# Dense/sparse split of blocks in passes 2 and 3 (`ND` 22 to 24), with the one-hot overlay behind `idx` and `wD` resized to match

A Trainium2 kernel in raw Bass, reviewed for correctness before it was run.

## The reference

~~~python
import numpy as np
import jax
import jax.numpy as jnp
def _softmax(x, axis=-1):
    return jax.nn.softmax(x, axis=axis)
def _gelu(x):
    return jax.nn.gelu(x, approximate=True)
def _silu(x):
    return jax.nn.silu(x)
def _sigmoid(x):
    return jax.nn.sigmoid(x)
def _layernorm(x, axis=-1, eps=1e-05):
    m = jnp.mean(x, axis=axis, keepdims=True)
    v = jnp.var(x, axis=axis, keepdims=True)
    return (x - m) / jnp.sqrt(v + eps)
def _scatter_add(tgt, idx, src, axis=0):
    return tgt.at[idx].add(src)
def _segment_sum(src, seg, n):
    return jax.ops.segment_sum(src, seg, n)
kernel_name = 'mk_gnn_resnorm_d4_gnn_r16_0c8bf1'
def setup_inputs(seed: int=0):
    np.random.seed(seed)
    _w = jnp.asarray
    def _rec_inputs():
        import jax
        import jax.numpy as jnp
        _gk = jax.random.key(seed)
        x = -0.0003713 + 1 * jax.random.normal(jax.random.fold_in(_gk, 1), (6250, 256), jnp.float32)
        _s = jax.random.randint(jax.random.fold_in(_gk, 2), (50000,), 0, 6250, jnp.int32)
        _d = jax.random.randint(jax.random.fold_in(_gk, 3), (50000,), 0, 6250, jnp.int32)
        _loop = jnp.arange(6250, dtype=jnp.int32)
        src = jnp.concatenate([_s, _d, _loop])
        dst = jnp.concatenate([_d, _s, _loop])
        _o = jnp.argsort(dst, stable=True)
        src = src[_o]
        dst = dst[_o]
        edge_weight = jax.random.uniform(jax.random.fold_in(_gk, 12), (106250,), jnp.float32, 0.0, 0.999999)
        return (x, src, dst, edge_weight)
    x, src, dst, edge_weight = _rec_inputs()
    def _L0_gnn_setup():
        import jax, jax.numpy as jnp
        import numpy as np
        N, IN_CH, HEADS, OUT_CH, E = (3125, 256, 4, 64, 50000)
        key = jax.random.key(seed)
        k1, k2, k3, k4, k5 = jax.random.split(key, 5)
        x = jax.random.normal(k1, (N, IN_CH), dtype=jnp.float32)
        edge_index = jax.random.randint(k2, (2, E), 0, N, dtype=jnp.int64)
        bw = float(np.sqrt(6.0 / (IN_CH + HEADS * OUT_CH)))
        ba = float(np.sqrt(6.0 / (HEADS + OUT_CH)))
        weight = jax.random.uniform(k3, (IN_CH, HEADS * OUT_CH), jnp.float32, -bw, bw)
        attn_l = jax.random.uniform(k4, (HEADS, OUT_CH), jnp.float32, -ba, ba)
        attn_r = jax.random.uniform(k5, (HEADS, OUT_CH), jnp.float32, -ba, ba)
        return {'x': x, 'edge_index': edge_index, 'weight': weight, 'attn_l': attn_l, 'attn_r': attn_r}
    _L0_gnn_all = _L0_gnn_setup()
    _L0_gnn_in = {k: v for k, v in _L0_gnn_all.items() if k in ('weight', 'attn_l', 'attn_r')}
    del _L0_gnn_all
    def _L1_gnn_setup():
        import jax, jax.numpy as jnp
        import numpy as np
        N_NODES = 3125
        key = jax.random.key(seed)
        k1, k2, k3 = jax.random.split(key, 3)
        x = jax.random.normal(k1, (N_NODES, 256), dtype=jnp.float32)
        W = jax.random.normal(k2, (256, 256), dtype=jnp.float32) * (1.0 / np.sqrt(256))
        edge_index = jax.random.randint(k3, (2, 100000), 0, N_NODES, dtype=jnp.int64)
        return {'x': x, 'W': W, 'edge_index': edge_index}
    _L1_gnn_all = _L1_gnn_setup()
    _L1_gnn_in = {k: v for k, v in _L1_gnn_all.items() if k in ('W',)}
    del _L1_gnn_all
    def _L2_gnn_setup():
        import jax, jax.numpy as jnp
        import numpy as np
        N_NODES = 3125
        N_EDGES = 100000
        D = 256
        def gcn_layer(x, row, col, w, W, b, n):
            x = x @ W
            deg = jax.ops.segment_sum(w, col, num_segments=n)
            dinv = jnp.where(deg > 0, jax.lax.rsqrt(deg), jnp.zeros((), x.dtype))
            norm = dinv[row] * w * dinv[col]
            out = jax.ops.segment_sum(norm[:, None] * x[row], col, num_segments=n)
            return out + b
        key = jax.random.key(seed)
        ks = jax.random.split(key, 6)
        X = jax.random.normal(ks[0], (N_NODES, D), dtype=jnp.float32)
        edge_index = jax.random.randint(ks[1], (2, N_EDGES), 0, N_NODES, dtype=jnp.int64)
        edge_weight = jax.random.uniform(ks[2], (N_EDGES,), dtype=jnp.float32)
        scale = 1.0 / np.sqrt(D)
        W1 = jax.random.normal(ks[3], (D, D), dtype=jnp.float32) * scale
        b1 = jnp.zeros((D,), dtype=jnp.float32)
        W2 = jax.random.normal(ks[4], (D, D), dtype=jnp.float32) * scale
        b2 = jnp.zeros((D,), dtype=jnp.float32)
        return {'X': X, 'edge_index': edge_index, 'edge_weight': edge_weight, 'W1': W1, 'b1': b1, 'W2': W2, 'b2': b2}
    _L2_gnn_all = _L2_gnn_setup()
    _L2_gnn_in = {k: v for k, v in _L2_gnn_all.items() if k in ('W1', 'b1', 'W2', 'b2')}
    del _L2_gnn_all
    def _L3_gnn_setup():
        import jax, jax.numpy as jnp
        import numpy as np
        key = jax.random.key(seed)
        k1, k2, k3 = jax.random.split(key, 3)
        N, E, D_IN, D_OUT = (6250, 200000, 256, 256)
        x = jax.random.normal(k1, (N, D_IN), dtype=jnp.float32)
        W = jax.random.normal(k2, (D_OUT, D_IN), dtype=jnp.float32) * (1.0 / np.sqrt(D_IN))
        edge_index = jax.random.randint(k3, (2, E), 0, N, dtype=jnp.int32)
        return {'x': x, 'W': W, 'edge_index': edge_index}
    _L3_gnn_all = _L3_gnn_setup()
    _L3_gnn_in = {k: v for k, v in _L3_gnn_all.items() if k in ('W',)}
    del _L3_gnn_all
    return {'x': x, 'src': src, 'dst': dst, 'edge_weight': edge_weight, 'L0_gnn_weight': _L0_gnn_in['weight'], 'L0_gnn_attn_l': _L0_gnn_in['attn_l'], 'L0_gnn_attn_r': _L0_gnn_in['attn_r'], 'L1_gnn_W': _L1_gnn_in['W'], 'L2_gnn_W1': _L2_gnn_in['W1'], 'L2_gnn_b1': _L2_gnn_in['b1'], 'L2_gnn_W2': _L2_gnn_in['W2'], 'L2_gnn_b2': _L2_gnn_in['b2'], 'L3_gnn_W': _L3_gnn_in['W']}
def reference(x, src, dst, edge_weight, L0_gnn_weight, L0_gnn_attn_l, L0_gnn_attn_r, L1_gnn_W, L2_gnn_W1, L2_gnn_b1, L2_gnn_W2, L2_gnn_b2, L3_gnn_W):
    import jax
    import jax.numpy as jnp
    def _L0_gnn_ref(x, edge_index, weight, attn_l, attn_r):
        import jax, jax.numpy as jnp
        import numpy as np
        N, IN_CH, HEADS, OUT_CH, E = (3125, 256, 4, 64, 50000)
        heads, out_ch = attn_l.shape
        n = x.shape[0]
        xt = jnp.matmul(x, weight).reshape(-1, heads, out_ch)
        row, col = (edge_index[0], edge_index[1])
        alpha_l = jnp.einsum('ehd,hd->eh', xt[row], attn_l)
        alpha_r = jnp.einsum('ehd,hd->eh', xt[col], attn_r)
        alpha = jax.nn.softmax(jax.nn.leaky_relu(alpha_l + alpha_r, 0.01), axis=1)
        tmp = jnp.einsum('nh,nhd->nd', alpha[:n], xt[col[:n]])
        out = jnp.broadcast_to(tmp[:, None, :], (n, heads, out_ch))
        return out.reshape(n, heads * out_ch)
    def _L1_gnn_ref(x, W, edge_index):
        import jax, jax.numpy as jnp
        import numpy as np
        N_NODES = 3125
        N = x.shape[0]
        src, dst = (edge_index[0], edge_index[1])
        h = x @ W
        deg = jax.ops.segment_sum(jnp.ones_like(dst, dtype=h.dtype), dst, num_segments=N)
        deg_inv_sqrt = jnp.where(deg > 0, jax.lax.rsqrt(jnp.maximum(deg, 1)), 0.0)
        norm = deg_inv_sqrt[src] * deg_inv_sqrt[dst]
        msgs = h[src] * norm[:, None]
        out = jax.ops.segment_sum(msgs, dst, num_segments=N)
        return out
    def _L2_gnn_ref(X, edge_index, edge_weight, W1, b1, W2, b2):
        import jax, jax.numpy as jnp
        import numpy as np
        N_NODES = 3125
        N_EDGES = 100000
        D = 256
        def gcn_layer(x, row, col, w, W, b, n):
            x = x @ W
            deg = jax.ops.segment_sum(w, col, num_segments=n)
            dinv = jnp.where(deg > 0, jax.lax.rsqrt(deg), jnp.zeros((), x.dtype))
            norm = dinv[row] * w * dinv[col]
            out = jax.ops.segment_sum(norm[:, None] * x[row], col, num_segments=n)
            return out + b
        n = X.shape[0]
        loop = jnp.arange(n, dtype=edge_index.dtype)
        row = jnp.concatenate([edge_index[0], loop])
        col = jnp.concatenate([edge_index[1], loop])
        w = jnp.concatenate([edge_weight, jnp.ones((n,), X.dtype)])
        h = jax.nn.relu(gcn_layer(X, row, col, w, W1, b1, n))
        h = jax.nn.relu(gcn_layer(h, row, col, w, W2, b2, n))
        return h
    def _L3_gnn_ref(x, W, edge_index):
        import jax, jax.numpy as jnp
        import numpy as np
        N = x.shape[0]
        loops = jnp.arange(N, dtype=edge_index.dtype)
        src = jnp.concatenate([edge_index[0], loops])
        dst = jnp.concatenate([edge_index[1], loops])
        deg = jax.ops.segment_sum(jnp.ones_like(src, dtype=x.dtype), src, num_segments=N)
        deg_rsqrt = jax.lax.rsqrt(deg)
        vals = deg_rsqrt[src] * deg_rsqrt[dst]
        h = x @ W.T
        msgs = vals[:, None] * h[dst]
        out = jax.ops.segment_sum(msgs, src, num_segments=N)
        return out
    edge_index = jnp.stack([src, dst])
    x = _layernorm(x + _L0_gnn_ref(x, edge_index, L0_gnn_weight, L0_gnn_attn_l, L0_gnn_attn_r), axis=-1)
    x = _layernorm(x + _L1_gnn_ref(x, L1_gnn_W, edge_index), axis=-1)
    x = _layernorm(x + _L2_gnn_ref(x, edge_index, edge_weight, L2_gnn_W1, L2_gnn_b1, L2_gnn_W2, L2_gnn_b2), axis=-1)
    x = _layernorm(x + _L3_gnn_ref(x, L3_gnn_W, edge_index), axis=-1)
    return x
_drawn_inputs = setup_inputs
def setup_inputs(seed=0):
    import zlib
    import numpy as np
    out = dict(_drawn_inputs(seed))
    spreads = {'L2_gnn_b1': (0.0, 0.1), 'L2_gnn_b2': (0.0, 0.1)}
    factors = {}
    for name, (base, spread) in spreads.items():
        noise = np.random.default_rng([zlib.crc32(name.encode()), seed]).standard_normal(out[name].shape)
        drawn = base * np.exp(spread * noise) if base else spread * noise
        out[name] = jnp.asarray(drawn.astype(out[name].dtype))
    for name, factor in factors.items():
        out[name] = (out[name] * factor).astype(out[name].dtype)
    return out
~~~

## The kernel before

This version passed the check below.

Parts that the change does not touch are left out, as marked.

~~~python
from contextlib import ExitStack
import concourse.bass as bass
from concourse import mybir
F32 = mybir.dt.float32
F32R = mybir.dt.float32r
BF16 = mybir.dt.bfloat16
I32 = mybir.dt.int32
U32 = mybir.dt.uint32
ALU = mybir.AluOpType
ACT = mybir.ActivationFunctionType
AX = mybir.AxisListType
N, D, E = 6250, 256, 106250
P = 128
NBK = 49
LAST = N - (NBK - 1) * P
EC = 831
ETAIL = E - (P - 1) * EC
NC = 18
HC = NC // 2
SPAN = NC * P
NK = NBK * NC
NPR = 25
NPOS = NPR + 1
ND = {2: 22, 3: 22}
NB0 = {p: NBK - n for p, n in ND.items()}
DN0 = {2: 0, 3: ND[2] * 7, 4: (ND[2] + ND[3]) * 7}
NDW = max(ND.values())
NBW = NBK - NDW
D1 = [1, 4, 7, 10, 13, 16, 19, 22]
GB1 = [b for b in range(NBK) if b not in D1]
G1 = {b: n for n, b in enumerate(GB1)}
PW = {b: i for i, b in enumerate([*range(NBW, NBK), *D1])}
NC1 = 13
PERM, FIRST_PAIR, LAST_PAIR = 9, 6, 6
NM1, HOT_AHEAD = 7, 4
CB, NB = 2, 4
NBT = (NPOS + CB - 1) // CB
AHEAD, LEAD, SLACK = {2: 6, 3: 26}, {2: 42, 3: 49}, {2: 10, 3: 24}
TAIL = 2
EPS = 1e-5
NG, NM, NX = 7, 4, 4
GB = 13
GROUPS = [0, 7, 14, 21, 28, 35, 42, 46, 49]
NGRP = len(GROUPS) - 1
GROUP_OF = [sum(b >= g for g in GROUPS[1:]) for b in range(NBK)]
DB = 7
NDEG = (EC + 7) // 8
ROW_AT, WINDOW_AT, TURN_AT = 3, 8, (11, 12, 13)
DIGIT_AT = (20, 21, 22, 23, 24, 25, 26)
DEGREE_AT, ROOT_AT = 31, 32
EARLY_AT = ((7, 14, 18), (20, 32, 34), (33, 39, 44), (34, 44, None), (39, None, None))
AMONG = {28 + 10 * x // 7: x for x in range(14)}
NRAW, SCALE_AT = 5, 38
NSG, PB_ = 13, 7
M0, NMP = 18, 6
MERGED = range(M0, M0 + NMP)
MB0, MB1 = 2 * M0, 2 * (M0 + NMP)
KEPT = [m_ for m_ in range(NSG) if 2 * m_ not in MERGED]
NKEPT = len(KEPT)
NCOL, NOWN = 25, 4
TAIL4 = 8
NG4, NM4, NR4 = 7, 3, 3
SELF = NCOL + NOWN
CAST_PARTS = [(0, 3), (3, 5), (5, 7)]
KEYS_AT = 11
NAW, NR = 4, 3
RINGS, HOTS = {2: 5, 3: 7}, {2: 8, 3: 10}
ROWS_BEFORE, HOTS_BEFORE, SUMS_LATER = {2: 3, 3: 4}, {1: HOT_AHEAD, 2: 2, 3: 3}, {2: 3, 3: 4}
CLOSE_BY = 24
FILL_C = 1
SG = 3
TW = 4
TG = [range(c, min(c + TW, NC)) for c in range(0, NC, TW)]
HEAD = (0, 1, 2, 5, 6, 3, 4)
HEAD_BLOCKS = [PB_ * i + j for i in HEAD for j in range(PB_)]
HEAD_PARTS = [range(0, 4), range(4, PB_)]
NHEAD = 2 * len(HEAD)
class Lane:
    def __init__(self, e):
        self.e, self.past = e, {}
    def wait_ge(self, sem, value):
        if value > self.past.get(sem, 0):
            self.past[sem] = value
            self.e.wait_ge(sem, value)
def rows_of(b):
    return LAST if b == NBK - 1 else P
def group(g):
    return slice(GROUPS[g], GROUPS[g + 1])
def by_due(steps):
    return sorted(steps, key=lambda x: x[0])
def follow_first(groups, blocks_before):
    V_, S_, T_ = [], [], []
    pos = 0
    def put(*step):
        nonlocal pos
        V_.append((pos, step))
        pos += 1
        return pos - 1
    ready = [(0, b) for b in range(blocks_before)]
    groups = list(groups)
    def open_(g):
        for i in range(3):
            k = put("soft", g, i)
        S_.append((k + 1, ("exp", g)))
    open_(groups[0])
    for n, g in enumerate(groups):
        blocks = list(range(GROUPS[g], GROUPS[g + 1]))
        for i in range(3, 6):
            put("soft", g, i)
        stages = ("mul", "mix", "sum", "stat", "aggr")
        for s in range(len(blocks) + len(stages) - 1):
            for j in reversed(range(len(stages))):
                if 0 <= s - j < len(blocks):
                    put(stages[j], blocks[s - j])
        k = put("norm", g, 0)
        S_.append((k + 1, ("root", g)))
        if n + 1 < len(groups):
            open_(groups[n + 1])
        for i in range(1, 6):
            k = put("norm", g, i)
        for i, b in enumerate(blocks):
            S_.append((k + 1 + i, ("normalize", b)))
            if blocks_before > 0:
                ready.append((k + 2 + i, b))
    k = 0
    for at_, b in ready:
        k = max(at_, k)
        T_.extend([(k, ("turn", b)), (k + 5, ("multiply", b))])
        S_.extend([(k + 1, ("turned", b)), (k + 6, ("table", b))])
        k += 4
    return by_due(V_), by_due(S_), by_due(T_)
EARLY = len(EARLY_AT)
LATE = range(GROUPS[EARLY], NBK)
BEHIND = [g for g, at_ in enumerate(EARLY_AT) if at_[2] is None]
SHARED = list(range(GROUPS[BEHIND[0]], NBK))[1::2]
def follow_late():
    V_, S_, T_ = [], [], []
    pos = 0
    def put(*step):
        nonlocal pos
        V_.append((pos, step))
        pos += 1
        return pos - 1
    for i in range(3):
        k = put("soft", EARLY, i)
    S_.append((4, ("exp", EARLY)))
    for n, g in enumerate(BEHIND):
        if EARLY_AT[g][1] is None:
            S_.append((8, ("root", g)))
        S_ += [(9 + 18 * n + 3 * i, ("normalize", b)) for i, b in enumerate(range(GROUPS[g], GROUPS[g + 1])) if b not in SHARED]
    for i in range(3, 6):
        put("soft", EARLY, i)
    ready = [(0, b) for b in range(len(AMONG), LATE[0])]
    stages = ("mul", "mix", "sum", "stat", "aggr")
    waiting = []
    def norm(g):
        for i in range(1, 6):
            k = put("norm", g, i)
        for i, b in enumerate(range(GROUPS[g], GROUPS[g + 1])):
            if b not in SHARED:
                S_.append((k + 1 + i, ("normalize", b)))
            ready.append((k + 3 + i, b))
    for s in range(len(LATE) + len(stages) - 1):
        for j in reversed(range(len(stages))):
            if 0 <= s - j < len(LATE):
                b = LATE[s - j]
                put(stages[j], b)
                if stages[j] == "aggr" and b + 1 in GROUPS:
                    k = put("norm", GROUP_OF[b], 0)
                    S_.append((k + 1, ("root", GROUP_OF[b])))
                    waiting.append((s + 2, GROUP_OF[b]))
        while waiting and waiting[0][0] <= s:
            norm(waiting.pop(0)[1])
    put("tops", 0)
    for _, g in waiting:
        norm(g)
    k = 0
    for at_, b in ready:
        k = max(at_, k)
        T_.extend([(k, ("turn", b)), (k + 4, ("multiply", b))])
        S_.extend([(k + 1, ("turned", b)), (k + 5, ("table", b))])
        k += 3
    S_ += [(k + 3, ("build", "dup", 0)), (k + 6, ("build", "totals", 0)), (k + 9, ("build", "cells", 0))]
    T_ += [(k + 5, ("build", "totals", 0)), (k + 6, ("build", "rank", 0)), (k + 7, ("build", "rank2", 0))]
    T_ += [(k + 8, ("build", "permute", 0, c)) for c in range(NC)]
    return by_due(V_), by_due(S_), by_due(T_)
BUILD0 = [("tops", 1), ("cellhot", 0), ("pieces",), ("pick", 0), ("pick2", 0), ("pack", 0), ("full", 0), ("over", 0), ("less", 0), ("slots", 0), ("load", 0),
          *(("place", 0, c) for c in range(0, NC, SG))]
FIRST = [follow_first([g], 0) for g in range(EARLY)] + [follow_late()]
def first_early():
    out = [[] for _ in range(NBK)]
    for g, (e, r, n) in enumerate(EARLY_AT):
        if r is not None:
            out[r].append(("root", g))
        out[e].append(("exp", g))
        if n is not None:
            for i, b in enumerate(range(GROUPS[g], GROUPS[g + 1])):
                out[min(n + i, NBK - 1)].append(("normalize", b))
    for b in range(NRAW):
        out[SCALE_AT + b].append(("scale", b))
    return out
FIRST_EARLY = first_early()
# ... lines 203 to 222 left out
def dense_of(p, k):
    return min(ND[p] * NBK, LEAD[p] + k * (ND[p] * NBK - LEAD[p]) // (chunks_of(p) - SLACK[p]))
def early_units(p, k):
    return min(AHEAD[3], TAIL * max(0, k + 1 - (chunks_of(2) - SLACK[2]))) if p == 2 else 0
# ... lines 227 to 230 left out
BORDER = build_order()
# ... lines 232 to 235 left out
PACE = pace()
# ... lines 237 to 240 left out
COLUMNS = columns()
COLUMNS_AT = {ks[-1] - NG + 1: i for i, ks in enumerate(COLUMNS) if i > 1}
# ... lines 243 to 256 left out
ORDER = {0: list(range(NBK)), **{p: [b for _, b in complete(p)] for p in (1, 2, 3)}}
PLACE = {p: {b: i for i, b in enumerate(order)} for p, order in ORDER.items()}
def follow_pass(p):
    V_, S_, T_ = [], [], []
# ... lines 261 to 301 left out
FOLLOW = [None] + [follow_pass(p) for p in (1, 2, 3)]
# ... lines 303 to 319 left out
BATCHES = [(i, batch) for i, b in enumerate(BORDER) for batch in batches_of(b)]
BATCH = {(BATCHES[n_][0], j): (n_, q) for n_ in range(len(BATCHES)) for q, j in enumerate(BATCHES[n_][1])}
PAIRED = [(i, j) for i, b in enumerate(BORDER) for j in positions_of(b) if pair_at(b, j) not in MERGED]
# ... lines 323 to 331 left out
PAIR_COUNT = numbered((i, j) for i, j in PAIRED if ends_bank(BORDER[i], j) or (plain(BORDER[i]) and ends_batch(i, j)))
COUNT_COUNT, WEIGH_COUNT = (numbered((i, j) for i, b in enumerate(BORDER) if dense(b) for j in range(NPOS) if ends_bank(b, j) or ends_batch(i, j))
# ... lines 334 to 352 left out
def build_steps():
    V_, S_, T_ = [], [], []
# ... lines 355 to 397 left out
BUILD = build_steps()
def head_steps():
    V_, S_, T_ = [], [], []
    end = chunks_of(3)
    k0 = min(k for k in range(end) if dense_of(3, k) >= ND[3] * NBK) + 2
    there = {b: d + 1 for d, (kind, b) in FOLLOW[3][1] if kind == "table"}
    k = 0
# ... lines 405 to 411 left out
HEAD_STEPS = head_steps()
# ... lines 413 to 443 left out
def general(nc, ctx, a, out, XS, TAB, settled):
    sb = lambda n, s, d=F32: ctx.enter_context(nc.sbuf_tensor(n, s, d))
    GX, GA = sb("GX", [P, NBK, D]), sb("GA", [P, NBK, D])
# ... lines 447 to 463 left out
    GP = [ctx.enter_context(nc.psum_tensor(f"GP{i}", [P, 512], F32)) for i in range(8)]
    s_gv, s_gp, s_ga, s_gi, s_gd, s_gz, s_gq, s_gs, s_go = (
        ctx.enter_context(nc.semaphore(f"s_g_{n}")) for n in ("v", "p", "a", "i", "d", "z", "q", "s", "o"))
    s_gg = {q: ctx.enter_context(nc.semaphore(f"s_g_g{q}")) for q in (1, 2, 3, 4)}
# ... lines 468 to 590 left out
    def tensor(e):
# ... lines 592 to 618 left out
        for q in (1, 2, 3, 4):
            for b in range(NBK):
# ... lines 621 to 627 left out
                e.wait_ge(s_gv, at["xT", q, b])
                W_ = gWt if q == 4 else gW[q - 1]
                e.matmul(GP[6][:, 0:D], gxT[:, 0, :], W_[:, 0, :], start=True, stop=False)
                e.matmul(GP[6][:, 0:D], gxT[:, 1, :], W_[:, 1, :], start=False, stop=True).then_inc(s_gp, 1)
            sums(("sum", q), gG, D)
    def gpsimd(e):
        e.wait_ge(s_gv, at["begin"])
        e.iota(giota[:, :], [[1, GB * P]], base=0, channel_multiplier=0, allow_small_or_imprecise_dtypes=True).then_inc(s_gi, 1)
        e.iota(gpid[:, :], [[1, 1]], base=0, channel_multiplier=1, allow_small_or_imprecise_dtypes=True).then_inc(s_gi, 1)
        e.memset(gone[:, :], 1.0).then_inc(s_gq, 1)
        for q in (1, 2, 3, 4):
            e.wait_ge(s_gs, 16 * NBK * q)
            e.wait_ge(s_gz, 16 * 4)
            for g in range(len(groups)):
                base = at[("sum", q), g]
                with e.Fori(0, EC) as i:
                    e.wait_ge(s_gv, i * 4 + (base + 3))
                    e.wait_ge(s_gq, i + (gg0[q] + g * EC + 1))
                    e.tensor_tensor(gseen[:, :], gone[:, :], gone[:, :], ALU.mult).then_inc(s_gq, 1)
                    e.indirect_dma_start(gG[:, :], None, TAB[q],
                                         bass.IndirectOffsetOnAxis(ap=gic[:, 0:1], axis=0)).then_inc(s_gg[q], 16)
    def sync(e):
        def dma(dst, src, s_):
            e.dma_start(dst, src).then_inc(s_, 16)
        e.wait_ge(s_gv, at["begin"])
        for t_, n_ in ((gki[0], "dst"), (gki[1], "src"), (gw, "edge_weight")):
            dma(t_[0:112, :], a[n_][0:112 * EC].rearrange("(p c) -> p c", c=EC), s_gd)
            dma(t_[112:127, :], a[n_][112 * EC:127 * EC].rearrange("(p c) -> p c", c=EC), s_gd)
            dma(t_[127:128, 0:ETAIL], a[n_][127 * EC:E].rearrange("(p c) -> p c", p=1), s_gd)
        dma(GX[:, :, :].rearrange("p b d -> p (b d)"), XS, s_gd)
        for t_, n_ in zip(gW, ("L1_gnn_W", "L2_gnn_W1", "L2_gnn_W2", "L3_gnn_W")):
            dma(t_[:, :, :], a[n_].rearrange("(t p) d -> p t d", p=P), s_gd)
        for t_, n_ in zip(gb, ("L2_gnn_b1", "L2_gnn_b2")):
            dma(t_[:, :], a[n_].rearrange("(o d) -> o d", o=1).to_broadcast([P, D]), s_gd)
        for q in (1, 2, 3, 4):
            dma(TAB[q][0:1, :], gz[0:1, 0:D], s_gz)
        for q in (1, 2, 3, 4):
            for b in range(NBK):
                e.wait_ge(s_gv, at["tab", q, b])
                dma(TAB[q][1 + b * P:1 + b * P + rows_of(b), :], GA[0:rows_of(b), b, :], s_gs)
        for b in range(NBK):
            e.wait_ge(s_gv, at["norm", 4, b])
            dma(out[b * P:b * P + rows_of(b), :], GX[0:rows_of(b), b, :], s_go)
        e.wait_ge(s_go, NBK * 16)
    return vector, scalar, tensor, gpsimd, sync
def program(nc, a, out):
    dr = lambda n, s, d=F32: nc.dram_tensor(n, s, d, kind="Internal").ap()
    TAB = [None] + [dr(f"T{i}", (N + 1, D)) for i in range(1, 5)]
    XS = dr("XS", (P, NBK * D))
    AT = dr("AT", (NSG, P, NBK * 512), BF16)
    AT0 = dr("AT0", (P, NBK * 512))
    AW = dr("AW", (NDW, P, 2 * NPR * P))
    with ExitStack() as ctx:
        flag = ctx.enter_context(nc.sbuf_tensor("flag", [1, 1], I32))
        named = {}
        def sem(n):
            if n not in named:
                named[n] = ctx.enter_context(nc.semaphore(n))
            return named[n]
        def tiles(stack):
            return lambda n, s, d=F32: stack.enter_context(nc.sbuf_tensor(n, s, d))
        whole = ExitStack()
        sb = tiles(whole)
        X = sb("X", [P, NBK, D])
        st, mv = sb("st", [P, NBK, 6]), sb("mv", [P, NBK, 2])
        q2 = sb("q2", [P, NBK, 2])
        rq = [sb(f"rq{i}", [P, NBK, 2]) for i in range(5)]
        nmr, dk = sb("nmr", [P, NBK]), sb("dk", [P, NBK])
        d1, d2, d3 = (sb(f"d{i}", [P, NBK]) for i in range(3))
        rstd = rq[4]
        bank = [whole.enter_context(nc.psum_tensor(f"PS{i}", [P, 512], F32)) for i in range(8)]
        PA, PT, PH, PR, PC = bank[0:2], bank[2], bank[3], bank[4], bank[5]
        PB = [bank[6], bank[7]]
        half = lambda t_, i: t_[:, (i % 2) * D:(i % 2 + 1) * D]
        bank1 = lambda b: PT if b in D1 else PA[G1[b] % 2]
        turns = lambda i: (PT, PA[1])[i % 2] if i < 3 * NBK else bank1(ORDER[1][i - 3 * NBK]) if i < 4 * NBK else PT
        projected = lambda p, b: (PH, PA[0])[b % 2] if p == 1 else bank1(b) if p == 2 else PH
        last = ExitStack()
        sb = tiles(last)
        HH = sb("HH", [P, 2, NBK, D], F32R)
        cr = [sb(f"cr{i}", [P, PB_, 512], F32R) for i in range(2)]
        br = [sb(f"br{i}", [P, PB_, 512], BF16) for i in range(3)]
        last.close()
        passes = ExitStack()
        sb = tiles(passes)
        H = sb("H", [P, NBK, D])
        rows4 = ExitStack()
        sb = tiles(rows4)
        H4 = sb("H4", [P, NBK, D])
        aw = [sb(f"aw{i}", [P, 7, P]) for i in range(NAW)]
        rows4.close()
        early = ExitStack()
        sb = tiles(early)
        win = sb("win", [P, 3, HC * P], I32)
        fst, rowi = sb("fst", [P, 2], I32), sb("rowi", [P, 1], U32)
        fstf, row98, o98, part, thr = (sb(n_, [P, 1]) for n_ in ("fstf", "row98", "o98", "part", "thr"))
        irep16 = sb("irep16", [P, 16, 6], BF16)
        dhb = [sb(f"dhb{i}", [P, 3 * DB, 16, 6], BF16) for i in range(2)]
        dha = [sb(f"dha{i}", [P, 3 * DB, 8, 6], BF16) for i in range(2)]
        adig, bdig = sb("adig", [P, NBK, NC], BF16), sb("bdig", [P, NBK, NC], BF16)
        ti = sb("ti", [P, NBK, NC], I32)
        pick8 = sb("pick8", [P, 8, P])
        mask6 = sb("mask6", [P, 8, 6])
        m6 = sb("m6", [P, DB, 48])
        dsum = sb("dsum", [P, NBK, 8])
        W1 = sb("Wt0", [P, 2, D])
        al, alb = sb("al", [P, NBK, 4]), sb("alb", [P, NBK, 4])
        amx, asum = sb("amx", [P, NBK]), sb("asum", [P, NBK])
        srcN, dstN = sb("srcN", [P, NBK], U32), sb("dstN", [P, NBK], U32)
        cnt = sb("cnt", [P, 2 * NBK])
        off98, pi = sb("off98", [P, 1]), [sb(f"pi{i}", [P, 1], I32) for i in range(3)]
        st98, sti = sb("st98", [P, 1]), sb("sti", [P, 1], U32)
        degI, dkI = sb("degI", [P, NBK]), sb("dkI", [P, NBK])
        keyi = sb("keyi", [P, EC], I32)
        early.close()
        late = ExitStack()
        sb = tiles(late)
        first_rows_ = sb("first_rows_", [P, KEYS_AT, D])
        keyS = sb("keyS", [P, EC], I32)
        tS = [sb(f"tS{i}", [P, EC], I32) for i in range(2)]
        merging = sb("merging", [P, 1572])
        late.close()
        sb = tiles(passes)
        celltab = sb("celltab", [P, NPR, NPOS], BF16)
        iob, irepD = sb("iob", [P, D], BF16), sb("irepD", [P, P, CB], BF16)
        OH = [sb(f"OH{i}", [P, NC, NPOS], BF16) for i in range(2)]
        OT = [sb(f"OT{i}", [P, NC, NMP], BF16) for i in range(2)]
        OHP = sb("OHP", [P, NC, 5, NPOS], BF16)
        sel, slot0 = sb("sel", [P, NC, NPOS + NMP]), sb("slot0", [P, NC])
        celld = [sb(f"celld{i}", [P, NC, 2], BF16) for i in range(2)]
        topd = [sb(f"topd{i}", [P, NC, 2], BF16) for i in range(2)]
        payd = [sb(f"payd{i}", [P, NC, 5, 2], BF16) for i in range(2)]
        S = sb("S", [P, HC, P], BF16)
        soh = [sb(f"soh{i}", [P, CB, D], BF16) for i in range(NB)]
        doh = [sb(f"doh{i}", [P, P, CB], BF16) for i in range(NB)]
        atp = [sb(f"atp{i}", [P, 512], BF16) for i in range(4)]
        wdoh = [sb(f"wdoh{i}", [P, 3, P, CB], BF16) for i in range(NB)]
        awp = [sb(f"awp{i}", [P, 512]) for i in range(3)]
        atf = [sb(f"atf{i}", [P, 512]) for i in range(2)]
        cf = [sb(f"cf{i}", [P, 512]) for i in range(2)]
        cellsG = sb("cellsG", [P, 2, NMP, NBK + 1], BF16)
        ownG = sb("ownG", [P, 2, 2 * NMP, 2], BF16)
        pay2 = sb("pay2", [P, NBK, 2, NC], BF16)
        slots, most = sb("slots", [P, NC]), sb("most", [P, NC])
        slot2 = sb("slot2", [P, NC, 2], BF16)
        top, topA = sb("top", [P, NBK, NC], BF16), sb("topA", [P, NBK, NC], BF16)
        clb = [sb(f"clb{i}", [P, 5, NPOS], BF16) for i in range(2)]
        clf = [sb(f"clf{i}", [P, NPOS, 2], BF16) for i in range(2)]
        clw = [sb(f"clw{i}", [P, NPOS]) for i in range(2)]
        payw = sb("payw", [P, len(PW), 3, NC], BF16)
        cell = sb("cell", [P, NBK, NC], BF16)
        lowerb, onesb, identb = (sb(n_, [P, P], BF16) for n_ in ("lowerb", "onesb", "identb"))
        prefix = sb("prefix", [P, NC * NPOS], BF16)
        prefixT = sb("prefixT", [P, NC * NMP], BF16)
        celltop, owntop = sb("celltop", [P, NMP], BF16), sb("owntop", [P, 2 * NMP], BF16)
        counted = [sb(f"counted{i}", [P, len(TG) + 1], BF16) for i in range(2)]
        fill2 = sb("fill2", [P, FILL_C])
        M_more = [sb(f"M{i}", [P, P]) for i in range(NM, NM1)]
        behind_pieces = sb("behind_pieces", [P, 136])
        second = ExitStack()
        W2 = tiles(second)("Wt1", [P, 2, D])
        second.close()
        R3 = sb("R3", [P, 2 * D], F32R)
        Gs = sb("Gs", [P, NG, D + 1])
        G = [Gs[:, i, :] for i in range(NG)]
        onehots = ExitStack()
        M = [tiles(onehots)(f"M{i}", [P, P]) for i in range(NM)] + M_more
        onehots.close()
        Mr = [sb(f"Mr{i}", [P, P], F32R) for i in range(NM)]
        def hots_behind(name, dtype):
            edges = ExitStack()
            t_ = tiles(edges)(name, [P, NBK, NC], dtype)
            edges.close()
            sb(f"{name}_kept", [P, NBW, NC], dtype)
            Mr.extend([sb(f"Mr{len(Mr) + i}", [P, P], F32R) for i in range(3)])
            sb(f"{name}_rest", [P, 16])
            return t_
        idx = hots_behind("idx", U32)
        dlo = sb("dlo", [P, NBK, NC])
        wD = hots_behind("wD", F32)
        iot, ident, ones = sb("iot", [P, P]), sb("ident", [P, P]), sb("ones", [P, P])
        pid = sb("pid", [P, 1])
        base128 = sb("base128", [P, NBK])
        W0 = sb("W0", [P, 2, 264])
        W3 = sb("Wt2", [P, 2, D])
        staged = ExitStack()
        tst = tiles(staged)("tst", [P, 2, D])
        staged.close()
        R4 = sb("R4", [P, 2 * D], F32R)
        W4, W4r = W0, tst
        b1 = sb("bc0", [P, D])
        unused = lambda t_: t_[:, NBW:NBK, :].rearrange("p b c -> p (b c)")
        b2 = unused(dlo)[:, 0:D]
        hb = [sb(f"hb{i}", [P, D]) for i in range(3)]
        atl, atr, wtmp = hb
        xT = [sb(f"xT{i}", [P, 2, P]) for i in range(NX // 2)]
        R = [sb(f"R{i}", [P, 2 * D], F32R) for i in range(NR - 1)]
        turned2 = ExitStack()
        xT += [tiles(turned2)(f"xT{i}", [P, 2, P]) for i in range(NX // 2, NX)]
        turned2.close()
        R.append(sb(f"R{NR - 1}", [P, 2 * D], F32R))
        R += [R3, R4]
        fourth = ExitStack()
        sb = tiles(fourth)
        key4, idx4 = sb("key4", [P, NMP, 2, SELF + 1]), sb("idx4", [P, NMP, 2, NCOL + NOWN], U32)
        degrees_ = ExitStack()
        sb = tiles(degrees_)
        hi, lof = sb("hi", [P, EC], BF16), sb("lof", [P, EC], BF16)
        irep2 = sb("irep2", [P, P, 2], BF16)
        big = [sb(f"big{i}", [P, 8 * (P + NBK)], BF16) for i in range(2)]
        degrees_.close()
        third = ExitStack()
        R += [tiles(third)(f"R{i}", [P, 2 * D], F32R) for i in range(len(R), RINGS[3])]
        third.close()
        sb = tiles(fourth)
        G4 = sb("G4", [P, NG4, D])
        Mr4 = [sb(f"Mr4{i}", [P, P], F32R) for i in range(NM4)]
        iot4 = sb("iot4", [P, P])
        fourth.close()
        sb = tiles(passes)
        counts1 = sb("counts1", [P, NBK * P], BF16)
        wrest = counts1[:, :].bitcast(F32)[:, 0:len(PW) * NC].rearrange("p (b c) -> p b c", c=NC)
        xT0 = xT + [counts1[:, (8 + i) * 2 * D:(9 + i) * 2 * D].bitcast(F32).rearrange("p (t n) -> p t n", t=2) for i in range(NX0 - NX)]
        edges4, bad4 = sb("edges4", [P, 1]), sb("bad4", [P, 3])
        tot, bad, ok = sb("tot", [P, 1]), sb("bad", [P, 1]), sb("ok", [P, 3])
        rt = [sb(f"rt{i}", [P, NBK]) for i in range(4)]
        rs = rt
        degS = sb("degS", [P, NBK])
        nodes = win[:, 2, 0:2 * P].rearrange("p (i n) -> p i n", i=2)
        apart = ti[:, 0:NPOS, :].rearrange("p b c -> p (b c)")
        apartT = ti[:, NPOS:NPOS + NMP, :].rearrange("p b c -> p (b c)")
        turnsT = dhb[0][:, :, :, :].rearrange("p g t i -> p (g t i)").bitcast(I32)[:, NPOS * NC:(NPOS + NMP) * NC]
        TC, TR = NC * NMP, NPOS * NC + len(TG)
        turns_ = dhb[0][:, :, :, :].rearrange("p g t i -> p (g t i)").bitcast(I32)[:, 0:NPOS * NC]
        junk = win[:, 0, 0:EC].bitcast(BF16)[:, 0:EC]
        heads = lambda t_: t_.rearrange("p (h d) -> p h d", h=4)
        KD, KS = (win[0:2 * NBK, i, :] for i in range(2))
        KW = win[0:2 * NBK, 2, :].bitcast(F32)
        s_v = sem("s_v")
        at = {}
        s_io, s_tr, s_xt, s_pj, s_ev = sem("s_io"), sem("s_tr"), sem("s_xt"), sem("s_pj"), sem("s_ev")
        s_mm, s_nt, s_st, s_wn, s_tot = sem("s_mm"), sem("s_nt"), sem("s_st"), sem("s_wn"), sem("s_tot")
        s_rw, s_ng, s_tw = sem("s_rw"), sem("s_ng"), sem("s_tw")
        s_dg, s_ds, s_sqd, s_ex, s_sq, s_nm, s_hid = (sem(n_) for n_ in ("s_dg", "s_ds", "s_sqd", "s_ex", "s_sq", "s_nm", "s_hid"))
        s_rk, s_pm, s_ce, s_pc, s_ar = sem("s_rk"), sem("s_pm"), sem("s_ce"), sem("s_pc"), sem("s_ar")
        s_tc, s_te, s_ct, s_du = (sem(n_) for n_ in ("s_tc", "s_te", "s_ct", "s_du"))
        s_cc, s_kc, s_cf, s_u1 = (sem(n_) for n_ in ("s_cc", "s_kc", "s_cf", "s_u1"))
        s_wg, s_kw, s_wc, s_dn, s_lo, s_hi = (sem(n_) for n_ in ("s_wg", "s_kw", "s_wc", "s_dn", "s_lo", "s_hi"))
        s_ap, s_wp = [sem(f"s_ap{i}") for i in range(4)], [sem(f"s_wp{i}") for i in range(3)]
        s_af = [sem(f"s_af{i}") for i in range(2)]
        s_el, s_e4 = [sem(f"s_el{i}") for i in range(4)], sem("s_e4")
        s_la = [sem(f"s_la{i}") for i in range(NAW)]
        s_t2 = [sem(f"s_t2{i}") for i in range(2)]
        s_t3, s_h3 = [sem(f"s_t3{i}") for i in range(2)], [sem(f"s_h3{i}") for i in range(8)]
        s_dgs, s_sq3, s_bad, s_w4, s_wt = sem("s_dgs"), sem("s_sq3"), sem("s_bad"), sem("s_w4"), sem("s_wt")
        s_cv, s_ca, s_p4, s_ld = sem("s_cv"), sem("s_ca"), sem("s_p4"), [sem(f"s_ld{i}") for i in range(3)]
        s_rk2, s_rw4, s_m4 = sem("s_rk2"), sem("s_rw4"), sem("s_m4")
        s_t4 = [sem(f"s_t4{i}") for i in range(4)]
        s_g4 = [sem(f"s_g4{i}") for i in range(NG4)]
        s_tb1, s_sc = sem("s_tb1"), sem("s_sc")
        s_g = [sem(f"s_g{i}") for i in range(NG)]
        s_xs, s_out = sem("s_xs"), sem("s_out")
        L = {n: sem(f"l_{n}") for n in ("w0", "dst0", "dst1", "row", "atl", "atr", "sN", "sNt", "dN", "dNt", "src", "win",
                                        "W1", "W2", "W3", "W4", "b1", "b2")}
        l_x = [sem(f"l_x{i}") for i in range(9)]
        def gather_of(n):
            return n % NG, 16 * (n // NG + 1)
        MOFF = {1: 0, 2: chunks_of(1), 3: chunks_of(1) + chunks_of(2), 4: chunks_of(1) + chunks_of(2) + chunks_of(3)}
        def ring(sizes):
            used_by, out = {}, {}
            for p in (2, 3):
                for k in range(chunks_of(p)):
                    m, i = MOFF[p] + k, k % sizes[p]
                    out[m] = i, used_by.get(i, MOFF[2] - 1) + 1
                    used_by[i] = m
            return out
        ROWS_AT, HOTS_AT = ring(RINGS), ring(HOTS)
        block_of = lambda p, k: GB1[k // NC] if p == 1 else k // NC
        def pass_gather(p, k):
            return 2 * NBK + MOFF[p] + k
        def turn_at(p, i):
            return 2 * NBK + (p - 1) * NBK + i
        def turn_of(p, b):
            return TURN0["table", b] if p == 1 else turn_at(p, PLACE[p - 1][b])
        def project_at(p, i):
            return NBK + (p - 1) * NBK + i
        def project_of(p, b):
            return PRODUCT0["table", b] if p == 1 else project_at(p, PLACE[p - 1][b])
        def project_with(n):
            if n >= len(TURNS0):
                return n - NBK
            kind, i = TURNS0[n]
            return PRODUCT0["rows", i // 2] if kind == "edge" else PRODUCT0["table", i]
        def places(n):
            return NX0 if n < len(TURNS0) else NX if n < turn_at(3, 0) else NX // 2
        def xT_of(n):
            return (xT0 if n < len(TURNS0) else xT)[n % places(n)]
        def slot_free(w, n):
            m = n - NG - 2 * NBK
            if m < 0:
                w.wait_ge(s_tr, TURN0["edge", n - NG] + 1)
            elif m < MOFF[2]:
                w.wait_ge(s_mm, m + 1)
            else:
                w.wait_ge(s_v, at["low", m])
        def weighed_before(i):
            return sum(b >= NBW for b in BORDER[:i])
        def counted_before(i):
            return sum(b in D1 for b in BORDER[:i])
        def fills():
            return [(kind, i, m_) for i, b in enumerate(BORDER) for m_ in range(NSG)
                    for kind in (("keep", "keepw") if b >= NBW else ("keep", "keepc") if b in D1 else ("keep",))
                    if kind != "keep" or m_ in KEPT]
        FILLS = fills()
        FILL = {x: i for i, x in enumerate(FILLS)}
        RING = [PB[0], PB[1], PH]
        def fill_bank(*which):
            return RING[FILL[which] % 3]
        def kept(kind, i, m_):
            if kind == "keepc":
                return s_kc, counted_before(i) * NSG + m_ + 1
            return (s_ar, i * NKEPT + KEPT.index(m_) + 1) if kind == "keep" else (s_kw, weighed_before(i) * NSG + m_ + 1)
        def fill_free(w, *which):
            i = FILL[which] - 3
            if i >= 0:
                w.wait_ge(*kept(*FILLS[i]))
        def read_through(w):
            w.wait_ge(s_pm, NC // SG * NBK)
            w.wait_ge(s_ce, NBK)
            w.wait_ge(s_pc, len(PAIR_COUNT))
            w.wait_ge(s_wg, len(WEIGH_COUNT))
            w.wait_ge(s_tw, NBT * NDW)
            w.wait_ge(s_cc, len(COUNT_COUNT))
            w.wait_ge(s_v, at["bad"])
            for i in range(3):
                w.wait_ge(s_wp[i], 16 * len(range(i, NSG, 3)))
        def built(w):
            for i in range(4):
                w.wait_ge(s_ap[i], 16 * len(range(i, NBK * (NKEPT - 1), 4)))
            for i in range(2):
                w.wait_ge(s_af[i], 16 * len(range(i, NBK, 2)))
            for i in range(3):
                w.wait_ge(s_wp[i], 16 * len(range(i, NDW * NSG, 3)))
            w.wait_ge(s_pc, len(PAIR_COUNT))
            w.wait_ge(s_wg, len(WEIGH_COUNT))
            w.wait_ge(s_cc, len(COUNT_COUNT))
            w.wait_ge(s_cf, NC1 * len(D1))
            w.wait_ge(s_u1, NC1 * len(D1))
            w.wait_ge(s_v, at["bad"])
        def high_pairs(B, g, g2):
            return B[:, 8 * P:8 * P + g * NBK].rearrange("p (q j g) -> p q j g", j=NBK, g=g2)
# ... lines 979 to 1000 left out
        PIECES = [(g, i) for g in KEPT[1:] for i in range(PB_)]
        wide = lambda g: 512 if g < NSG - 1 else P
        blocks_of = lambda g: range(4 * g, min(4 * g + 4, NBK))
        SIX = [PR, PC, PB[0], PB[1], PA[0], PA[1]]
# ... lines 1005 to 1023 left out
        def vector(e):
# ... lines 1025 to 1134 left out
            def soft(g, i):
                s7 = group(g) if g < EARLY else slice(LATE[0], NBK)
                n7 = s7.stop - s7.start
                A_, B_ = al[:, s7, :], alb[:, s7, :]
# ... lines 1139 to 1485 left out
            def behind_(step):
# ... lines 1487 to 1515 left out
                elif kind == "cellhot":
                    O_ = OH[j]
# ... lines 1518 to 1540 left out
                elif kind == "full":
                    after(("pick", i))
                    for g0, g1, t0 in merged_columns(own):
                        O_ = OH[j][:, :, t0:t0 + g1 - g0]
# ... lines 1545 to 2012 left out
        def tensor(e):
# ... lines 2014 to 2072 left out
            WT = {1: W1, 2: W2, 3: W3, 4: W4}
            WS = {1: "W1", 2: "W2", 3: "W3"}
# ... lines 2075 to 2112 left out
            def behind_(step):
# ... lines 2114 to 2126 left out
                if kind == "totals":
                    O_ = OH[i % 2]
# ... lines 2129 to 2138 left out
                elif kind == "rank":
                    O_ = OH[i % 2]
# ... lines 2141 to 2228 left out
            def unit(p, u):
# ... lines 2230 to 2233 left out
                if s_ == 0:
                    if d >= 2:
                        w.wait_ge(s_v, at["bias", b - 2] if p == 3 else at["sum", 2, b - 2])
                    elif p == 3:
                        w.wait_ge(s_v, at["sum", 2, NBK - 2 + (d - ND[2]) % 2])
                    else:
                        w.wait_ge(s_ar, NBK * NKEPT)
# ... lines 2241 to 2426 left out
        def sync(e):
# ... lines 2428 to 2483 left out
            def loads(p):
                free = lambda u: min(k for k in range(chunks_of(p) + 1) if dense_of(p, k) >= u)
                return [(free(max(0, 7 * (n_ - NAW + 1))), (load, p, n_)) for n_ in range(ND[p] * 7)]
            def stores(p):
                return [(d + 1 + (ROWS_BEFORE[p] if p > 1 else 0), (store, p + 1, s_[1])) for d, s_ in FOLLOW[p][1] if s_[0] == "table"]
# ... lines 2489 to 2578 left out
def kernel(**inputs):
# ... lines 2580 to 2584 left out
    for name, v in inputs.items():
        v = np.ascontiguousarray(v)
        arrays[f"in_{name}"] = v
        args[name] = nc.dram_tensor(f"in_{name}", v.shape, mybir.dt.from_np(v.dtype), kind="ExternalInput").ap()
    out = nc.dram_tensor("out_0", (N, D), F32, kind="ExternalOutput").ap()
# ... lines 2590 to 2593 left out
~~~

## The change

Passes 2 and 3 process some destination blocks as dense weighted-adjacency matmuls and the rest by per-edge gathers. The change moves two more blocks per pass to the dense side, so each of these passes has 450 gather chunks instead of 486. The three extra one-hot tiles that reuse the no longer needed tail of `idx` and `wD` now start two blocks earlier. The filler after them grows from 16 to 48 words so that the overlay still spans the whole edge table.

~~~diff
--- before.py
+++ after.py
@@ -20,9 +20,9 @@
 SPAN = NC * P
 NK = NBK * NC
 NPR = 25
 NPOS = NPR + 1
-ND = {2: 22, 3: 22}
+ND = {2: 24, 3: 24}
 NB0 = {p: NBK - n for p, n in ND.items()}
 DN0 = {2: 0, 3: ND[2] * 7, 4: (ND[2] + ND[3]) * 7}
 NDW = max(ND.values())
 NBW = NBK - NDW
@@ -799,9 +799,9 @@
             t_ = tiles(edges)(name, [P, NBK, NC], dtype)
             edges.close()
             sb(f"{name}_kept", [P, NBW, NC], dtype)
             Mr.extend([sb(f"Mr{len(Mr) + i}", [P, P], F32R) for i in range(3)])
-            sb(f"{name}_rest", [P, 16])
+            sb(f"{name}_rest", [P, 48])
             return t_
         idx = hots_behind("idx", U32)
         dlo = sb("dlo", [P, NBK, NC])
         wD = hots_behind("wD", F32)
~~~

## The check

The check is the build for the chip, then a run in the instruction-level simulator with its race detector on. The run must end, and the outputs must be finite and agree with the reference within bounds. The ways it can end:

A. it passes
B. a data race: two accesses to the same memory (SBUF, PSUM or DRAM) that nothing orders, a PSUM bank conflict among them
C. a semaphore race: a wait that different increments can meet, or an increment or clear that is not ordered with a wait and can change what the wait sees
D. deadlock or hang: instructions wait on each other for ever, whether the build finds the cycle, the simulator stops, or the run times out
E. NaN or inf turns up in an output or on the way
F. wrong values: finite, but they differ from the reference by more than the check allows
G. a read of memory that was never written or still holds another tile's data, or an access out of bounds
H. the build refuses the kernel: no space, an operand or instruction that the hardware rules do not allow, or a check of the builder such as low-precision accumulation
I. the chip stops the program with an error

## The review, before the run

Derived constants: `NDW` goes 22→24 and `NBW` 27→25. `chunks_of(2)` and `chunks_of(3)` appear to go 486→450, while pass 1 stays at 41·18 = 738. The largest entry of `D1` is 22, below 25, so `PW` stays free of duplicates, with 24+8 = 32 entries.

**Overlay in `hots_behind`.** `idx` holds 49·18 = 882 words. After the change, 25·18 + 3·128 + 48 = 882, an exact cover. With 32-byte rounding, the kept part takes 1824 bytes, the one-hots 1536 and the rest 192. That totals 3552, which is also `idx` rounded up, so `dlo` cannot land on `idx`. `wD` has the same arithmetic.

**Contents under the overlay.** `Mr4` now starts at about block 25 of `idx`. Passes 2 and 3 gather only blocks 0–24. A slot's first use in `ring` takes `used_by.get(i, MOFF[2] - 1) + 1`, which waits for every pass 1 matmul. The pass 1 gathers that read `idx` are therefore finished.

**`b2 = unused(dlo)[:, 0:D]`.** The region has 24·18 = 432 words and 256 are needed. It moves to earlier blocks, whose pass 1 readers finish sooner.

**`wrest`.** It takes 32·18 = 576 fp32 words, or 2304 bytes of `counts1`. The `xT0` views start at byte 8192. `key4` plus `idx4` span 2848 bytes, so the degree tiles behind them are not reached.

**SBUF space.** `payw` grows 3240→3456 bytes, +192 after rounding; `idx` and `wD` add nothing. Adding up the allocations gives about 226.9 KB per partition against 224 KiB (229,376 bytes). The Trainium skill's SBUF page leaves about 208 KiB after the default descriptor scratch. The previous version already exceeded that and built, so the reservation must be smaller. About 2.4 KB remains before it, and its size is not shown.

**Shifted overlays.** All tiles after `payw` move by 192 bytes up to `idx`, by 64 for the one-hots inside the overlays, then by 192 again.
- `H4` plus `aw` end 64512 bytes past `H`. `M_more` ended exactly there and now ends at 64704. `R3`, `W2` and `Gs` therefore move further from `aw`.
- `cell` now reaches 100 bytes into `aw[3]`. Its readers belong to the build, and `read_through` waits for `at["bad"]`.
- `Mr4` now reaches 32 bytes into `br[0]`. `br[0]` already covered `Mr5`, whose last user was chunk 485, the final one. Its load therefore already had to follow the last pass 3 matmul.
- `Mr8` and `Mr9` now serve the last two chunks (448, 449) and lie partly in `br[1]`. `br[1]` also holds `ident` and `W4`, used by the last turn and projection, which follow those matmuls.
- `W3` ends at 93152, below the `br[1]` end at 93184. `R4` and `xT1` still straddle the same boundaries.

**PSUM banks of dense blocks.** `at["sum", 2, NBK - 2 + (d - ND[2]) % 2]` gives 47 for d=0 and 48 for d=1. 24 is even like 22, so the parity holds.

**Pacing and deadlock.** `dense_of(2, k)` runs at 1134/440 = 2.58 units per chunk and `dense_of(3, k)` at 1127/426 = 2.65. Loads run three tiles (21 units) ahead, about 8 chunks, still beyond `ROWS_BEFORE` of 3 and 4. In pass 2, dense block 14 and sparse block 14 both complete at chunk 269. The old pacing had such a tie at chunk 71 and ran. A dense bank comes back after about 19 chunks instead of 22, with sums placed only a few chunks after completion. `early_units` still reaches 20.

**Counts.** `s_wp` (`NDW * NSG`), `s_tw` (`NBT * NDW`), `DN0` and `MOFF` all derive from the changed constants.

**Numerics.** Two more blocks use the dense path that 22 blocks already used. The same `payw` format carries their weights.

The least trusted place is the shifted address overlay around `aw`, `cr` and `br`, whose load waits are partly out of view. After it come the vector backlog at 9.2 chunks per block and the unseen SBUF limit.

Chances: A 67%, B 9%, C 2%, D 8%, E 1%, F 3%, G 3%, H 6%, I 1%.

Forecast: A

## The result

The version failed with a data race.

~~~text
RaceCondition: Single-core race (core 0)
WRITE(H4) without proper synchronization with prior op WRITE(merging) which is DVE instruction #4498, but this WRITE is only synchronized with DVE instructions through #4483.
Prior Instruction I-7499 : DVE TensorScalarPtr out=[dt.float32@merging_set+1500:[[1572, 128], [1, 24]]] in=[dt.bfloat16@ownG_set+24:[[48, 128], [1, 24]], 0.5] op0=AluOpType.is_ge reverse0=False op1=AluOpType.bypass reverse1=False apply_transpose=False is_tensor_scalar_addr=False is_scalar_tensor_tensor=False is_tensor_tensor_scan=False negate_second_output=False  update:S[s_v]++1
Current Instruction I-25468 : ACT Activation wait:S[s_pj]>=150 out=[dt.float32@H4_set+6656:[[12544, 128], [1, 256]]] in=[dt.float32@PS3_set:[[512, 128], [1, 256]], 0, dt.float32@d1_set+26:[[49, 128], [1, 1]], 0] func=ActivationFunctionType.Copy  update:S[s_ev]++1
~~~

## The repair

A later version passed the same check. Against the failing version:

~~~diff
--- before.py
+++ after.py
@@ -29,19 +29,19 @@
 D1 = [1, 4, 7, 10, 13, 16, 19, 22]
 GB1 = [b for b in range(NBK) if b not in D1]
 G1 = {b: n for n, b in enumerate(GB1)}
 PW = {b: i for i, b in enumerate([*range(NBW, NBK), *D1])}
 NC1 = 13
 PERM, FIRST_PAIR, LAST_PAIR = 9, 6, 6
 NM1, HOT_AHEAD = 7, 4
 CB, NB = 2, 4
 NBT = (NPOS + CB - 1) // CB
-AHEAD, LEAD, SLACK = {2: 6, 3: 26}, {2: 42, 3: 49}, {2: 10, 3: 24}
+AHEAD, LEAD, SLACK = {2: 6, 3: 24}, {2: 42, 3: 49}, {2: 10, 3: 24}
 TAIL = 2
 EPS = 1e-5
 NG, NM, NX = 7, 4, 4
 GB = 13
 GROUPS = [0, 7, 14, 21, 28, 35, 42, 46, 49]
 NGRP = len(GROUPS) - 1
 GROUP_OF = [sum(b >= g for g in GROUPS[1:]) for b in range(NBK)]
 DB = 7
 NDEG = (EC + 7) // 8
@@ -56,19 +56,19 @@
 MERGED = range(M0, M0 + NMP)
 MB0, MB1 = 2 * M0, 2 * (M0 + NMP)
 KEPT = [m_ for m_ in range(NSG) if 2 * m_ not in MERGED]
 NKEPT = len(KEPT)
 NCOL, NOWN = 25, 4
 TAIL4 = 8
 NG4, NM4, NR4 = 7, 3, 3
 SELF = NCOL + NOWN
 CAST_PARTS = [(0, 3), (3, 5), (5, 7)]
-KEYS_AT = 11
+KEYS_AT = 9
 NAW, NR = 4, 3
 RINGS, HOTS = {2: 5, 3: 7}, {2: 8, 3: 10}
 ROWS_BEFORE, HOTS_BEFORE, SUMS_LATER = {2: 3, 3: 4}, {1: HOT_AHEAD, 2: 2, 3: 3}, {2: 3, 3: 4}
 CLOSE_BY = 24
 FILL_C = 1
 SG = 3
 TW = 4
 TG = [range(c, min(c + TW, NC)) for c in range(0, NC, TW)]
 HEAD = (0, 1, 2, 5, 6, 3, 4)
~~~

## Which parts matter

Each of these was run through the same check:

- only the part of the repair at lines 38 to 38 (from `AHEAD, LEAD, SLACK = {2: 6, 3: 26}, {2: 42, 3: 49}, {2: 10, 3: 24}`) of the failing version: failed with a data race, as before
- only the part of the repair at lines 65 to 65 (from `KEYS_AT = 11`) of the failing version: deadlocked ("DeadlockException: Deadlock detected! / simulate(): machine quiescent with 49 timeline(s) still parked — deadlock: /   core 0 I-10000: parked on DeviceAcquire { device: Engine { engine: DVE, component: WAIT_STAGE }, role: OTHER, parts: DeviceParts { mask: 65535, mode: 0 } }")

## Why

The fault is an overlay sized for the old first dense block. `H4` opens the `rows4` stack, and `first_rows_` opens the `late` stack. Both start at the same address, just after `H`, so `H4` shares memory with `keyS`, `tS` and `merging`.

`first_rows_ = sb("first_rows_", [P, KEYS_AT, D])` keeps the first 11 blocks of `H4` clear of those tables. Per partition, counted in fp32 words from that common start with 32-byte rounding:
- `first_rows_` covers 0 to 2815 (11·256).
- `keyS` and the two `tS` take 3·832 = 2496 words, so `merging` starts at 5312.
- `merging` holds 1572 words and ends at 6883.

With `ND` at 22, `NBW` was 27 and the first dense block started at word 27·256 = 6912, 28 words beyond `merging`. Only sparse blocks 11 to 26 lay on the shared words.

With `ND` at 24, `NBW` is 25. Blocks 25 and 26 start at words 6400 and 6656, inside `merging`, and they are now dense. As a sparse block, 26 was the last of its pass, ending at chunk 485 of 486. If the dense blocks run upward from `NBW`, `dense_of(2, k)` reaches 49 units at k = 3 and 98 at k = 22. Block 25 then completes near chunk 3, sparse block 0 near chunk 17 and block 26 near chunk 22.

That agrees with the message. `project_at(3, i)` is 147 + i, so `s_pj>=150` fits the third projection, and `d1_set+26` names block 26. The ACT write covers `H4` words 6656 to 6911. The DVE write to `merging` at 1500 covers words 6812 to 6835, which are columns 156 to 179 of that row. ACT is ordered after DVE only through #4483, and the `merging` write is #4498.

`KEYS_AT = 9` removes this. `merging` then starts at 2304 + 2496 = 4800 and ends at 6371, below 6400. Ten would end at 6627, so nine is the largest value that fits. This is a cure: no dense row lies on the tables any more. The run with only the `AHEAD` line still raced, which agrees.

`AHEAD[3]` going from 26 to 24 does not cure the race. It removes a second fault: with `KEYS_AT` alone the kernel deadlocked. The printed `early_units` does not explain it, since over the chunks of pass 2 it reaches at most 2·10 = 20 under either value, so code left out above must matter. Both values equal `NBW - 1` (27 - 1, 25 - 1). One reading is that 26 units ahead would need a row whose sparse block is not finished, but no run shows this. The message names a parked DVE instruction and no cycle, so waiter and holder cannot be placed. It is also unsettled whether the deadlock comes from `ND` alone or needs the new `KEYS_AT`, which left-out lines may also read.

The `_rest` resize to 48 stays in the passing version and plays no part. Why block 25, which also lies on `merging`, was not reported first is not shown.

## On a chip

Yes, it could do harm. ACT and DVE run in parallel and only semaphores order them, as the Trainium skill's page "Trainium Architecture — The Big Picture" states, so row 26 of `H4` could end with comparison flags in columns 156 to 179, or `merging` could hold projected features. How often the timing would hide this is not shown.

## The review in hindsight

The review forecast A and gave B 9%. Its section on shifted overlays starts from "All tiles after `payw` move by 192 bytes" and follows only tiles whose addresses moved. In effect it took an overlay whose addresses stay put as safe.

`H4` and `late` do not move, but two of the rows of `H4` on those tables changed from sparse to dense and so are written far earlier. `H4` was checked only by its end: "`H4` plus `aw` end 64512 bytes past `H`". The `late` tiles were never laid over `H4`.

The printed lines were enough to raise the alarm. `KEYS_AT = 11` with the sizes of `keyS`, `tS` and `merging` ends at word 6883, just under 27·256 = 6912. A 28-word margin against exactly the old `NBW` suggests that the constant is tied to `ND`. The review already had pacing numbers that put early dense blocks at the start of pass 2.

It named `aw`, `cr` and `br` as the least trusted overlay, which was the wrong one. "`early_units` still reaches 20" is correct but said nothing about other readers of `AHEAD`; those are left out above.

## What to carry to other kernels

When a constant moves work from a late path to an early one, check every shared buffer by when each part is written as well as by where it lies. For each overlay, list the rows that touch the other tenant and the step at which they are now first written. A hand-set constant that fits the old split with a tiny margin, as `KEYS_AT` did, is probably derived from it and should be computed or asserted. After one fault is cured, check the other hand-set constants too: here the run with the `KEYS_AT` repair alone ended in a deadlock.
